# A change to a kernel

A Trainium2 kernel in raw Bass. Each change is traced through the code before it is run; then its result is given, and at the end why.

## The inputs

From the reference program:

~~~python
kernel_name = 'mk_early_fusion_embed_d1_tok_img768_r4_368948'
~~~

The reference program's inputs, by name, type and shape:

~~~text
x: float32 [4, 3, 224, 224]
x_txt: int32 [4, 512]
L0_tok_W: float32 [192, 768]
L0_tok_b: float32 [192]
L0_txt_basin_coords: float32 [32000, 64]
L0_txt_proj_w: float32 [192, 64]
L0_txt_norm_w: float32 [192]
L0_attn_time_decay: float32 [192]
L0_attn_time_first: float32 [192]
L0_attn_time_mix_k: float32 [1, 1, 192]
L0_attn_time_mix_v: float32 [1, 1, 192]
L0_attn_time_mix_r: float32 [1, 1, 192]
L0_attn_Wk: float32 [192, 192]
L0_attn_Wv: float32 [192, 192]
L0_attn_Wr: float32 [192, 192]
L0_attn_Wo: float32 [192, 192]
L0_ffn_Wg: float32 [192, 8]
L0_ffn_W1: float32 [8, 192, 384]
L0_ffn_b1: float32 [8, 384]
L0_ffn_W2: float32 [8, 384, 192]
L0_ffn_b2: float32 [8, 192]
~~~

## The kernel

This version passes the check below. Parts that the changes do not touch are left out, as marked.

~~~python
import concourse.bass as bass
from concourse import mybir
from contextlib import ExitStack
B, CH, HW, PATCH = 4, 3, 224, 16
D, PD, BASIN, VOCAB = 192, CH * PATCH * PATCH, 64, 32000
NP_, NT = (HW // PATCH) ** 2, 512
T = NP_ + NT
E, H = 8, 384
DA, DB = 128, D - 128
PAIR = 2
ROUNDS = B // PAIR
KP, KH, MOVE = PD // 128, H // 128, T // 2
TILES = [(0, NP_ // 2), (NP_ // 2, NP_ // 2)] + [(NP_ + 128 * j, 128) for j in range(NT // 128)]
NTILE = len(TILES)
NIMG = NP_ // 2
K = 2
EXP_TILES = -(-PAIR * T // 128)
SLOT_TILES = (K * PAIR * T + E * 127) // 128
SLOTS = SLOT_TILES * ROUNDS * 128
EPS, LN_EPS, RMS_EPS, MAXNORM = 1e-15, 1e-5, 1e-8, 1.0 - 0.004
ZMAX = 1.0 - 1e-7
ROW = D + 2
NOWHERE = 65536.0
def build(nc, xp, tokw, tokb, ids, basin, projt, normw, chan, attwa, attwb,
          w1a, w1b, w2, b2, wga, wgb, out, slot_x, answers):
    fp32, i32, u32 = mybir.dt.float32, mybir.dt.int32, mybir.dt.uint32
    ALU, ACT, AX = mybir.AluOpType, mybir.ActivationFunctionType, mybir.AxisListType
    ctx = ExitStack()
    with ctx:
        def sb(name, shape, dt=fp32):
            return ctx.enter_context(nc.sbuf_tensor(name, shape, dt))
        def sem(name):
            return ctx.enter_context(nc.semaphore(name))
# ... lines 34 to 93 left out
        NALL, NSLOT = PAIR * NTILE, ROUNDS * SLOT_TILES
# ... lines 95 to 103 left out
        before = sb("before", [128, 128])
# ... lines 105 to 111 left out
        le = cnt[:].rearrange("p a e n -> p (a e n)")[:, 0:SLOT_TILES * E].rearrange("p (s e) -> p s e", e=E)
        emf = normw_s[:, 0:NSLOT]
        slot0 = sb("slot0", [128, 1])
        posf = spare[8].rearrange("p (k n) -> p k n", k=K)
        emap = sb("emap", [1, ROUNDS * SLOT_TILES], i32)
        pos = sb("pos", [128, ROUNDS, K * PAIR * NTILE], u32)
        prob_all = normw_s[:, NSLOT:NSLOT + ROUNDS * K * NALL].rearrange("p (i k n) -> p i k n", i=ROUNDS, k=K)
        def pairs_of(store, *widths):
            out, at = [], 0
            for w in widths:
                out.append([store[:, at + n * w:at + (n + 1) * w] for n in range(2)])
                at += 2 * w
            return out
        hid, yo = pairs_of(tokw_s[:].rearrange("p k d -> p (k d)"), H, D)
        hidt1 = sb("hidt1", [128, H])
# ... lines 127 to 130 left out
        NYG = K * PAIR * NTILE
        yg = [f[:, 0:NYG * D].rearrange("p (n k d) -> p n k d", k=K, d=D) for f in (xmf, kvrf)]
        NCLEAR = 5
        NZ = NSLOT // NCLEAR
        assert NZ * NCLEAR == NSLOT
        scr, scra = (dif.rearrange("p s t -> p (s t)")[:, at:at + D]
                     for at in (NZ * ROW, NZ * ROW + D))
        filler = dif.rearrange("p s t -> p (s t)")[:, 0:NZ * ROW]
        bank = [ctx.enter_context(nc.psum_tensor(f"bank{n}", [128, 512], fp32)) for n in range(8)]
# ... lines 140 to 158 left out
        x_in = [sem("x_in0"), sem("x_in1")]
        y_out = [sem("y_out0"), sem("y_out1")]
        w1_in, split_ready, xh_ready = sem("w1_in"), sem("split_ready"), sem("xh_ready")
        xt_mm, xt_ready, up_mm, hid_ready = sem("xt_mm"), sem("xt_ready"), sem("up_mm"), sem("hid_ready")
        ht_mm, ht_ready, down_mm, yo_ready = sem("ht_mm"), sem("ht_ready"), sem("down_mm"), sem("yo_ready")
        y_added = sem("y_added")
        carried, h_final = sem("carried"), sem("h_final")
        answers_in = [[sem(f"answers_in{i}{b}") for b in range(PAIR)] for i in range(ROUNDS)]
        IMG_T = [(b * NTILE + t, b * NP_ + t * NIMG) for b in range(B) for t in range(2)]
        TXT_T = [b * NTILE + 2 + j for b in range(B) for j in range(4)]
        ALL_T = [(b, t, *TILES[t]) for b in range(PAIR) for t in range(NTILE)]
        TRG = [(b, t0, t1, TILES[t0][0], sum(TILES[t][1] for t in range(t0, t1)))
               for b in range(PAIR) for t0, t1 in ((0, 4), (4, 6))]
        LN = 2
        NG = 2 * len(TRG)
        LANES = [0, 2, 1]
        KVR = [(m, LANES[at]) for m, at in ((0, 0), (0, 1), (1, 0), (2, 0), (0, 2), (1, 1), (2, 1), (1, 2), (2, 2))]
        NKVR = len(KVR) * 2
        W0, W1, W2, W3, W4 = 24, (24,20), 12, 8, 6
        UNROLL = 12
        LOAD_AT, STORE_AT = 36, 56
        ADD_AT = 46
        WITHIN, START, at = {}, 1, 1
        for where, n in (("sums", 10), ("project", 3), ("norm", 3), ("gate", 2), ("route", 2)):
            WITHIN[where] = range(at, at + n)
            at += n
        REST = at
        f32r = mybir.dt.float32r
        def r(ap):
            return ap.bitcast(f32r)
        block = ctx.enter_context(nc.Block())
        def hr(i, g, p):
            return h[0:p, i * NALL + g, :]
        def cleared(n):
            return slot_x[n * NZ * 128:(n + 1) * NZ * 128, :].rearrange("(p j) d -> p (j d)", p=128)
        def load_answers(eng, i, seqs):
            for par in range(2):
                eng.wait_ge(y_out[par], 16 * SLOT_TILES // 2 * (i + 1))
            for b in seqs:
                for t0, t1 in ((0, 2), (2, NTILE)):
                    (off, p), n = TILES[t0], t1 - t0
                    row = (i * PAIR + b) * T + off
                    src = answers[K * row:K * (row + n * p), :].rearrange("(t p k) d -> p t (k d)", p=p, k=K)
                    dst = yg[i][0:p, b * NTILE + t0:b * NTILE + t1].rearrange("p t k d -> p t (k d)")
                    eng.dma_start(dst, src).then_inc(answers_in[i][b], 16)
        def store_out(eng, i):
            eng.wait_ge(h_final, i + 1)
            for b in range(i * PAIR, (i + 1) * PAIR):
                for t0, t1 in ((0, 2), (2, NTILE)):
                    (off, p), n = TILES[t0], t1 - t0
                    dst = out[b:b + 1, off:off + n * p, :].rearrange("o (t p) d -> p (o t) d", p=p)
                    eng.dma_start(dst, h[0:p, b * NTILE + t0:b * NTILE + t1, :]).then_inc(out_done[i], 16)
        def gate_t(g):
            at = (0, 0, 0, TRG[1][4])[g]
            return bank[(0, 1, 2, 1)[g]][0:E, at:at + TRG[g][4]]
        TWOS = [(n, b, off, p) for n, (b, t, off, p) in enumerate(ALL_T) if n % 2 == 0]
        def h_two(i, n, p):
            return h[0:p, i * NALL + n:i * NALL + n + 2, :]
        def tr_place(g, cn):
            bk, at = ((0, 0), (1, 0), (2, 0), (2, 256))[g % 4]
            return bank[bk][:, at:at + cn]
        def two(j, p, ring):
            return bank[j % ring][0:p, 0:2 * D].rearrange("p (t d) -> p t d", t=2)
        @block.sync
        def _(sp):
            sp.dma_start(ids_s[:], ids).then_inc(ids_in, 16)
            for dst, src in ((tokw_s, tokw), (tokb_s, tokb.partition_broadcast(128)),
                             (normw_s, normw.partition_broadcast(128)), (projt_s, projt)):
                sp.dma_start(dst[:], src).then_inc(emb_w_in, 16)
            for dst, src in ((chan_s, chan), (attwa_s, attwa), (attwb_s, attwb)):
                sp.dma_start(dst[:], src).then_inc(att_w_in, 16)
            sp.wait_ge(rows_in, 16 * B * 4)
            for dst, src in ((w2_s, w2), (b2_s, b2), (wga_s, wga), (wgb_s, wgb)):
                sp.dma_start(dst[:], src).then_inc(ffn_w_in, 16)
            sp.wait_ge(filler_set, 1)
            for n in range(NCLEAR):
                sp.dma_start(cleared(n), filler).then_inc(filler_in, 16)
            sp.wait_ge(ys_ready, 3)
            sp.dma_start(w1raw[0], w1a).then_inc(w1_in, 16)
            sp.dma_start(w1raw[1][0:DB + 1], w1b).then_inc(w1_in, 16)
            def load(s, par, first=False):
                if not first:
                    sp.wait_ge(xt_ready, s - 1)
                sp.dma_start(xin[par], slot_x[bass.ds(s * 128, 128), :]).then_inc(x_in[par], 16)
            def loads(lo, hi):
                with sp.Fori(lo // 2, hi // 2) as q:
                    for par in range(2):
                        load(q * 2 + par, par)
            sp.wait_ge(scattered, 16 * NYG)
            load(0, 0, first=True)
            load(1, 1, first=True)
            load(2, 0)
            load(3, 1)
            loads(4, SLOT_TILES)
            sp.wait_ge(scattered, 16 * NYG * ROUNDS)
            loads(SLOT_TILES, LOAD_AT)
            load_answers(sp, 0, range(PAIR))
            loads(LOAD_AT, STORE_AT)
            store_out(sp, 0)
            loads(STORE_AT, NSLOT)
            for b in range(PAIR):
                load_answers(sp, ROUNDS - 1, [b])
            store_out(sp, ROUNDS - 1)
            for i in range(ROUNDS):
                sp.wait_ge(out_done[i], 16 * 2 * PAIR)
        @block.gpsimd
        def _(pool):
            nc.gpsimd.memset(ones[:], 1.0).then_inc(pool_c, 1)
            nc.gpsimd.memset(ident[:], 0.0).then_inc(pool_c, 1)
            nc.gpsimd.iota(eiota[:], [[1, E]], base=0, channel_multiplier=0,
                           allow_small_or_imprecise_dtypes=True).then_inc(pool_c, 1)
            pool.wait_ge(pool_c, 3)
            nc.gpsimd.affine_select(out=ident[:], in_=ident[:], compare_op=ALU.not_equal, fill=1.0, base=0,
                                    pattern=[[-1, 128]], channel_multiplier=1).then_inc(pool_c, 1)
            pool.wait_ge(idc_ready, 1)
            for j in range(B * 4):
                nc.gpsimd.indirect_dma_start(
                    out=rows[:, j, :], out_offset=None, in_=basin,
                    in_offset=bass.IndirectOffsetOnAxis(ap=idc[:, j:j + 1], axis=0)).then_inc(rows_in, 16)
            nc.gpsimd.memset(filler, NOWHERE).then_inc(filler_set, 1)
            nc.gpsimd.memset(all1[:], 1.0).then_inc(pool_c, 1)
            nc.gpsimd.memset(vmask[:], 1.0).then_inc(pool_c, 1)
            nc.gpsimd.iota(thr[:], [[128, EXP_TILES]], base=0, channel_multiplier=0,
                           allow_small_or_imprecise_dtypes=True).then_inc(pool_c, 1)
            nc.gpsimd.iota(siota[:], [[1, SLOT_TILES]], base=0, channel_multiplier=0,
                           allow_small_or_imprecise_dtypes=True).then_inc(pool_c, 1)
            pool.wait_ge(pool_c, 8)
            nc.gpsimd.affine_select(out=before[:], in_=all1[:], compare_op=ALU.is_gt, fill=0.0, base=0,
                                    pattern=[[1, 128]], channel_multiplier=-1).then_inc(pool_c, 1)
            for b in range(PAIR):
                for t0, n in ((0, 2), (2, NT // 128)):
                    nc.gpsimd.iota(place[:, b * NTILE + t0:b * NTILE + t0 + n], [[K * TILES[t0][1], n]],
                                   base=K * (b * T + TILES[t0][0]), channel_multiplier=K,
                                   allow_small_or_imprecise_dtypes=True).then_inc(pool_c, 1)
                cols = vmask[:, b * NTILE:b * NTILE + 2]
                nc.gpsimd.affine_select(out=cols, in_=cols, compare_op=ALU.is_gt, fill=0.0, base=NIMG,
                                        pattern=[[0, 2]], channel_multiplier=-1).then_inc(pool_c, 1)
            def scatter_rows(i, lo, hi):
                pool.wait_ge(pos_ready, i + 1)
                for n in range(lo, hi):
                    c, p = n % K * NALL + n // K, ALL_T[n // K][3]
                    nc.gpsimd.indirect_dma_start(
                        out=slot_x, out_offset=bass.IndirectOffsetOnAxis(ap=pos[0:p, i, c:c + 1], axis=0),
                        in_=nrm2[0:p, n // K, :], in_offset=None).then_inc(scattered, 16)
            def scatter_answers(s, par, col):
                pool.wait_ge(yo_ready, s + 1)
                if not isinstance(s, int):
                    pool.wait_ge(carried, s - first_in_loop + 1)
                    nc.gpsimd.tensor_tensor(carry[:], ones[0:1, :], ones[0:1, :], op=ALU.mult).then_inc(carried, 1)
                nc.gpsimd.indirect_dma_start(
                    out=answers, out_offset=bass.IndirectOffsetOnAxis(ap=dest[:, col:col + 1], axis=0),
                    in_=yo[par], in_offset=None, bounds_check=K * B * T - 1, oob_is_err=False).then_inc(y_out[par], 16)
            early = 4
            for i in range(ROUNDS):
                for at, l in enumerate(LANES):
                    g, (_, old, _, now) = i * 3 + at, exl[at % 2]
                    if i == ROUNDS - 1 and at == 2:
                        for s in range(early):
                            scatter_answers(s, s % 2, s % 4)
# ... lines 318 to 321 left out
                    nc.gpsimd.tensor_tensor(num[at % 2], old, psc[:, 0:T], op=ALU.mult).then_inc(num_parts, 1)
                    pool.wait_ge(num_parts, 2 * g + 2)
                    nc.gpsimd.tensor_tensor(num[at % 2], num[at % 2], nu2[:, l, :], op=ALU.add).then_inc(num_ready, 1)
                if i == 0:
                    pool.wait_ge(filler_in, 16 * NCLEAR)
                    scatter_rows(i, 0, NYG)
            done = WITHIN["route"][0] - 1
            for s in range(early, done):
                scatter_answers(s, s % 2, s % 4)
            for n in range(0, NYG, 3):
                scatter_rows(1, n, n + 3)
                scatter_answers(done, done % 2, done % 4)
                done += 1
            assert done <= SLOT_TILES - 2
            turns, first_in_loop = (NSLOT - done) // 4, done
            nc.gpsimd.memset(carry[:], 0.0).then_inc(carried, 1)
            with pool.Fori(0, turns) as q:
                for u in range(4):
                    scatter_answers(q * 4 + done + u, (done + u) % 2, (done + u) % 4)
            for s in range(done + 4 * turns, NSLOT):
                scatter_answers(s, s % 2, s % 4)
        @block.scalar
        def _(act):
            def gelu(s, par, first=False):
                act.wait_ge(up_mm, s + 1)
                if not first:
                    act.wait_ge(ht_mm, s - 1)
                nc.scalar.activation(hid[par], bank[5][:, 0:H], ACT.Gelu).then_inc(hid_ready, 1)
            def answer(s, par, first=False):
                act.wait_ge(down_mm, s + 1)
                if not first:
                    act.wait_ge(y_out[par], s * 8 - 8 * par)
                nc.scalar.activation(yo[par], bank[7][:, par * D:par * D + D], ACT.Copy).then_inc(yo_ready, 1)
            def x_high(s, par, first=False):
                act.wait_ge(xt_mm, s + 1)
                if not first:
                    act.wait_ge(up_mm, s - 1)
                at = par * 256
                nc.scalar.activation(r(xth[:, par]), bank[4][:, at:at + 128], ACT.Copy)
                nc.scalar.activation(r(xbh[0:DB, par]), bank[4][0:DB, at + 128:at + 256], ACT.Copy).then_inc(xh_ready, 1)
            def slot_step(s, par, next_up=True, next_x=True):
                answer(s - 1, 1 - par, first=isinstance(s, int) and s <= 2)
                if next_up:
                    gelu(s + 1, 1 - par)
                if next_x:
                    x_high(s + 2, par)
            def slot_steps(where):
                for s in WITHIN[where]:
                    slot_step(s, s % 2)
            for n in range(ROUNDS):
                cols = slice(n * PAIR * NP_, (n + 1) * PAIR * NP_)
                act.dma_start(xp_s[:, :, cols], xp[:, :, cols]).then_inc(xp_in[n], 16)
            for n in range(ROUNDS):
                cols = slice(n * PAIR * NP_, (n + 1) * PAIR * NP_)
                act.wait_ge(xp_in[n], 16)
                nc.scalar.activation(xsq[:, :, cols], xp_s[:, :, cols], ACT.Square).then_inc(xsq_ready, 1)
            for q in range(2 * B):
                act.wait_ge(img_sb, q + 1)
                if q:
                    act.wait_ge(img_S, q)
                nc.scalar.activation(scra[0:NIMG, :], mx[0:NIMG, q, 0:D], ACT.Square,
                                     accum_out=st[:, 1, q:q + 1]).then_inc(img_S, 1)
                if q in (3, 4):
                    for g in (2 * q - 6, 2 * q - 5):
                        act.wait_ge(rowt_mm, g + 1)
                        nc.scalar.activation(rowt[:, 4 * g:4 * g + 4, :], bank[2 + g % 2][0:BASIN, :].rearrange(
                            "p (j n) -> p j n", j=4), ACT.Copy).then_inc(rowt_ready, 1)
            act.wait_ge(img_S, 2 * B)
            act.wait_ge(a_vec, 1)
            nc.scalar.activation(st[:, 2:4, :], st[:, 0:2, :], ACT.Sqrt).then_inc(a_act, 1)
            act.wait_ge(a_vec, 2)
            nc.scalar.activation(st[:, 8, :], st[:, 7, :], ACT.Ln).then_inc(a_act, 1)
            act.wait_ge(a_vec, 3)
            nc.scalar.activation(st[:, 10, :], st[:, 9, :], ACT.Tanh, scale=0.5).then_inc(a_act, 1)
            for j in range(B * 4):
                act.wait_ge(emb_sb, j // 2 + 1)
                if j:
                    act.wait_ge(ss_ready, j)
                nc.scalar.activation(scra, h[:, TXT_T[j], :], ACT.Square, accum_out=ss[:, j:j + 1]).then_inc(ss_ready, 1)
            act.wait_ge(ss_ready, B * 4)
            nc.scalar.activation(rin[:], ss[:], ACT.Sqrt, scale=1.0 / D, bias=eps_s[:, 1:2]).then_inc(rms_ready, 1)
            for q in range(2 * B):
                act.wait_ge(sum_ready, q + 1)
                act.wait_ge(img_S, 2 * B + q)
                nc.scalar.activation(scra[0:NIMG, :], h[0:NIMG, IMG_T[q][0], :], ACT.Square,
                                     accum_out=st[:, 20, q:q + 1]).then_inc(img_S, 1)
            act.wait_ge(img_S, 4 * B)
            nc.scalar.activation(st[:, 21, :], st[:, 20, :], ACT.Sqrt).then_inc(a_act, 1)
            for i in range(ROUNDS):
                within = i == ROUNDS - 1
                def deviations(n, b):
                    act.wait_ge(var_ready, (i * LN + n) * PAIR + b + 1)
                    these = slice(b * NTILE, (b + 1) * NTILE)
                    nc.scalar.activation(rstd[:, these], mv[:, these, 1], ACT.Sqrt, bias=eps_s[:, 0:1]).then_inc(std_ready, 1)
                def transposed(n, b, dst):
                    for g in range(4 * b, 4 * b + 4):
                        act.wait_ge(tr_mm, (i * LN + n) * NG + (g + 2 if g % 4 == 2 else g + 1))
                        _, _, _, c0, cn = TRG[g // 2]
                        nc.scalar.activation(dst(b, g % 2, c0, cn), tr_place(g, cn)[0:DA if g % 2 == 0 else DB],
                                             ACT.Copy).then_inc(tr_done, 1)
                for b in range(PAIR):
                    deviations(0, b)
                for b in range(PAIR):
                    transposed(0, b, lambda b, part, c0, cn:
                               x3[:, b, 1 + c0:1 + c0 + cn] if part == 0 else
                               x3[DB * b:DB * b + DB, 2, 1 + c0:1 + c0 + cn])
                act.wait_ge(tr_done, (i * LN + 1) * NG)
                act.wait_ge(vec_c, 3)
                for m in range(3):
                    for l in range(3):
                        n = m * 3 + l
                        if n >= 2:
                            act.wait_ge(xm_ready, i * 9 + n - 1)
                        nc.scalar.activation(zb[n % 2], x3[:, l, 0:T], ACT.Copy,
                                             scale=unmix[:, 2 + m, l // 2:l // 2 + 1]).then_inc(z_ready, 1)
                def evacuate(first, last):
                    for n in range(2 * first, 2 * last):
                        m, l = KVR[n // 2]
                        half = n % 2 * MOVE
                        act.wait_ge(kvr_mm, i * NKVR + n + 1)
                        nc.scalar.activation(kvr[:, m, l, half:half + MOVE], bank[n % 8][:, 0:MOVE],
                                             ACT.Exp if m == 2 else ACT.Copy,
                                             scale=-1.0 if m == 2 else 1.0).then_inc(kvr_ready, 1)
                def exponentials(at):
                    g = i * 3 + at
                    if at == 2:
                        act.wait_ge(ys_ready, g - 1)
                    if at == 1:
                        act.wait_ge(kvr_mm, i * NKVR + 16)
                    for n, (s, sign) in enumerate(((0, 1.0), (2, -1.0), (1, 1.0), (3, -1.0))):
                        dst = exl[at % 2][s]
                        act.wait_ge(dif_ready, g + 1)
                        nc.scalar.activation(dst, dif[:, 2 * (at % 2) + s % 2, :], ACT.Relu, scale=sign)\
                            .then_inc(relu_ready, 1)
                        act.wait_ge(relu_ready, g * 4 + n + 1)
                        nc.scalar.activation(dst, dst, ACT.Exp, scale=-1.0).then_inc(ex_ready, 1)
                evacuate(0, 2)
                exponentials(0)
                evacuate(2, 5)
                exponentials(1)
                evacuate(5, 9)
                exponentials(2)
                if within:
                    x_high(0, 0, first=True)
                    x_high(1, 1, first=True)
                    gelu(0, 0, first=True)
                    gelu(1, 1, first=True)
                    x_high(2, 0)
                    slot_steps("sums")
                for b in range(PAIR):
                    deviations(1, b)
                for b, where in enumerate(("project", "norm")):
                    if within:
                        slot_steps(where)
                    transposed(1, b, lambda b, part, c0, cn: (na if part == 0 else nb)[:, b, c0:c0 + cn])
                if within:
                    slot_steps("gate")
                act.wait_ge(gap_ready, i + 1)
                nc.scalar.activation(pr[:, 1, :], pr[:, 0, :], ACT.Exp).then_inc(e2_ready, 1)
                if within:
                    slot_steps("route")
                for g, (b, _, _, c0, cn) in enumerate(TRG):
                    act.wait_ge(gt_mm, (i + 1) * len(TRG))
                    nc.scalar.activation(gatet[:, b, c0:c0 + cn], gate_t(g), ACT.Copy).then_inc(gt_ready, 1)
            rest = (NSLOT - 2 - REST) // 2
            with act.Fori(0, rest) as q:
                for u in range(2):
                    slot_step(q * 2 + REST + u, (REST + u) % 2)
            for s in range(REST + 2 * rest, NSLOT):
                slot_step(s, s % 2, next_up=s < NSLOT - 1, next_x=s < NSLOT - 2)
            answer(NSLOT - 1, (NSLOT - 1) % 2)
        @block.tensor
        def _(pe):
            def transpose_x(s, par):
                pe.wait_ge(x_in[par], s * 8 + 16 - 8 * par)
                at = par * 256
                nc.tensor.transpose(bank[4][:, at:at + 128], xin[par][:, 0:DA], ident[:])
                nc.tensor.transpose(bank[4][0:DB, at + 128:at + 256], xin[par][:, DA:D], ident[:]).then_inc(xt_mm, 1)
            def up(s, par, e):
                pe.wait_ge(xt_ready, s + 1)
                xh, xl, one = xth[:, par], xtl[:, par], xbh[0:DB + 1, par]
                parts = ((xh, w1ah), (xl, w1ah), (xh, w1al), (one, w1bh), (xbl[0:DB, par], w1bh[0:DB]), (one, w1bl))
                for n, (x, w) in enumerate(parts):
                    last = nc.tensor.matmul(bank[5][:, 0:H], r(x), r(w[:, bass.ds(e, 1), :].rearrange("p o n -> p (o n)")),
                                            start=(n == 0), stop=(n == len(parts) - 1))
                last.then_inc(up_mm, 1)
            def transpose_h(s, par):
                pe.wait_ge(hid_ready, s + 1)
                for j in range(KH):
                    last = nc.tensor.transpose(bank[6][:, 128 * j:128 * j + 128],
                                               hid[par][:, 128 * j:128 * j + 128], ident[:])
                last.then_inc(ht_mm, 1)
            def down(s, par, e, first=False):
                pe.wait_ge(ht_ready, s + 1)
                if not first:
                    pe.wait_ge(yo_ready, s)
                for j in range(KH):
                    last = nc.tensor.matmul(bank[7][:, par * D:par * D + D], hidt[par][:, 128 * j:128 * j + 128],
                                            w2_s[:, bass.ds(e, 1), j, :].rearrange("p o n -> p (o n)"),
                                            start=(j == 0), stop=(j == KH - 1))
                last.then_inc(down_mm, 1)
            def expert(s):
                return pe.value_load(emap[0:1, bass.ds(s, 1)], min_val=0, max_val=E - 1)
            def slot_step(s, par, next_up=True, next_x=True):
                e_down = expert(s - 1)
                e_up = expert(s + 1) if next_up else None
                down(s - 1, 1 - par, e_down, first=isinstance(s, int) and s == 1)
                transpose_h(s, par)
                if next_up:
                    up(s + 1, 1 - par, e_up)
                if next_x:
                    transpose_x(s + 2, par)
            def slot_steps(where):
                for s in WITHIN[where]:
                    slot_step(s, s % 2)
            def keep_busy(n):
                for _ in range(n):
                    nc.tensor.matmul(bank[4][:, 0:128], ident[:], ident[:], start=True, stop=True)
            pe.wait_ge(pool_c, 4)
            keep_busy(W0)
            pe.wait_ge(emb_w_in, 16 * 4)
            def rows_transposed(lo, hi):
                pe.wait_ge(rows_in, 16 * B * 4)
                for g in range(lo, hi):
                    if g >= 2:
                        pe.wait_ge(rowt_ready, g - 1)
                    for j in range(4):
                        last = nc.tensor.transpose(bank[2 + g % 2][0:BASIN, 128 * j:128 * j + 128],
                                                   rows[:, 4 * g + j, :], ident[:])
                    last.then_inc(rowt_mm, 1)
            def projected(lo, hi):
                for j in range(lo, hi):
                    pe.wait_ge(rowt_ready, j // 4 + 1)
                    if j >= 8 and j % 2 == 0:
                        pe.wait_ge(emb_sb, j // 2 - 3)
                    last = nc.tensor.matmul(bank[4 + j // 2 % 4][:, (j % 2) * D:(j % 2) * D + D], rowt[:, j, :],
                                            projt_s[:], start=True, stop=True)
                    if j % 2:
                        last.then_inc(emb_mm, 1)
            for q in range(2 * B):
                pe.wait_ge(xp_in[q // 4], 16)
                if q >= 2:
                    pe.wait_ge(img_sb, q - 1)
                c0 = IMG_T[q][1]
                for k in range(KP):
                    nc.tensor.matmul(bank[q % 2][0:NIMG, 0:D], xp_s[:, k, c0:c0 + NIMG], tokw_s[:, k, :],
                                     start=(k == 0), stop=(k == KP - 1))
                pe.wait_ge(xss_ready, q // 4 + 1)
                nc.tensor.matmul(bank[q % 2][0:NIMG, D:D + 1], xss[:, c0:c0 + NIMG], ones[:],
                                 start=True, stop=True).then_inc(img_mm, 1)
                if q in (3, 4):
                    rows_transposed(2 * (q - 3), 2 * (q - 2))
                if q in (5, 6):
                    projected(8 * (q - 5), 8 * (q - 4))
            for i in range(ROUNDS):
                within = i == ROUNDS - 1
                def transposes(n, b):
                    for g in range(4 * b, 4 * b + 4):
                        _, t0, t1, c0, cn = TRG[g // 2]
                        f0, fn = (0, DA) if g % 2 == 0 else (DA, DB)
                        if g >= 4 and g % 4 != 3:
                            pe.wait_ge(tr_done, (i * LN + n) * NG + (4 if g % 4 == 2 else g - 3))
                        for t in range(t0, t1):
                            if g % 2 == 0:
                                pe.wait_ge(nrm_ready, (i * LN + n) * NALL + b * NTILE + t + 1)
                            off, p = TILES[t]
                            last = nc.tensor.transpose(tr_place(g, cn)[0:fn, off - c0:off - c0 + p],
                                                       (nrm, nrm2)[n][0:p, b * NTILE + t, f0:f0 + fn], ident[0:p, 0:p])
                        last.then_inc(tr_mm, 1)
                if i == 0:
                    pe.wait_ge(emb_sb, 2 * B)
                    pe.wait_ge(a_act, 4)
                keep_busy(W1[i])
                transposes(0, 0)
                transposes(0, 1)
                keep_busy(W2)
                pe.wait_ge(att_w_in, 16 * 3)
                for n in range(NKVR):
                    (m, l), half = KVR[n // 2], n % 2
                    pe.wait_ge(xm_ready, i * 9 + 3 * m + 3)
                    if n >= 8:
                        pe.wait_ge(kvr_ready, i * NKVR + n - 7)
                    cols = slice(half * MOVE, half * MOVE + MOVE)
                    outs = [(l, 0, DA, 0)] if l < 2 else [(b, DA, D, DB * b) for b in range(PAIR)]
                    for b, o0, o1, at in outs:
                        dst = bank[n % 8][at:at + o1 - o0, 0:MOVE]
                        nc.tensor.matmul(dst, attwa_s[:, m, o0:o1], xm[:, m, b, cols], start=True, stop=False)
                        last = nc.tensor.matmul(dst, attwb_s[DB * b:DB * b + DB, m, o0:o1],
                                                xm[DB * b:DB * b + DB, m, 2, cols], start=False, stop=True)
                    last.then_inc(kvr_mm, 1)
                pe.wait_ge(kvr_ready, (i + 1) * NKVR)
                if within:
                    pe.wait_ge(emap_ready, ROUNDS - 1)
                    pe.wait_ge(split_ready, 1)
                    transpose_x(0, 0)
                    up(0, 0, expert(0))
                    transpose_x(1, 1)
                    transpose_h(0, 0)
                    up(1, 1, expert(1))
                    transpose_x(2, 0)
                    slot_steps("sums")
                else:
                    pe.wait_ge(psc_ready, (i + 1) * 3)
                    keep_busy(W3)
                for j, (n, b, off, p) in enumerate(TWOS):
                    pe.wait_ge(ys_ready, i * 3 + 2 + b)
                    if j >= 4:
                        pe.wait_ge(o_added, i * len(TWOS) + j - 3)
                    for t in range(2):
                        dst, tok = two(j, p, 4)[:, t, :], slice(off + t * p, off + t * p + p)
                        nc.tensor.matmul(dst, ys[:, b, tok], attwa_s[:, 3, :], start=True, stop=False)
                        last = nc.tensor.matmul(dst, ys[DB * b:DB * b + DB, 2, tok], attwb_s[DB * b:DB * b + DB, 3, :],
                                                start=False, stop=True)
                    last.then_inc(o_mm, 1)
                pe.wait_ge(ffn_w_in, 16 * 4)
                for b, where in enumerate(("project", "norm")):
                    if within:
                        slot_steps(where)
                    pe.wait_ge(o_added, (i + 1) * len(TWOS))
                    transposes(1, b)
                    pe.wait_ge(tr_done, (i * LN + 1) * NG + 4 * (b + 1))
                    for t, (off, p) in enumerate(TILES):
                        at = E * (b * NTILE + t)
                        dst = bank[3][0:p, at:at + E]
                        nc.tensor.matmul(dst, na[:, b, off:off + p], wga_s[:], start=True, stop=False)
                        last = nc.tensor.matmul(dst, nb[:, b, off:off + p], wgb_s[:], start=False, stop=True)
                last.then_inc(gate_mm, 1)
                if within:
                    slot_steps("gate")
                else:
                    keep_busy(W4)
                pe.wait_ge(mask_ready, i + 1)
                flat = rmask[:].rearrange("p e n -> p (e n)")
                nc.tensor.matmul(bank[3][:, 0:E * NALL], before[:], flat, start=True, stop=True)
                nc.tensor.matmul(bank[3][:, E * NALL:2 * E * NALL], all1[:], flat, start=True, stop=True)\
                    .then_inc(rank_mm, 1)
                pe.wait_ge(gate_ready, i + 1)
                for g, (b, t0, t1, c0, _) in enumerate(TRG):
                    for t in range(t0, t1):
                        off, p = TILES[t]
                        last = nc.tensor.transpose(gate_t(g)[:, off - c0:off - c0 + p],
                                                   gate[0:p, b * NTILE + t, :], ident[0:p, 0:p])
                    last.then_inc(gt_mm, 1)
                if within:
                    slot_steps("route")
                pe.wait_ge(gt_ready, (i + 1) * len(TRG))
                for j, (n, b, off, p) in enumerate(TWOS):
                    if j >= 3:
                        pe.wait_ge(bias_added, i * len(TWOS) + j - 2)
                    for t in range(2):
                        last = nc.tensor.matmul(two(j, p, 3)[:, t, :], gatet[:, b, off + t * p:off + t * p + p], b2_s[:],
                                                start=True, stop=True)
                    last.then_inc(bias_mm, 1)
            pe.wait_ge(emap_ready, ROUNDS)
            turns = (NSLOT - 2 - REST) // UNROLL
            with pe.Fori(0, turns) as q:
                for u in range(UNROLL):
                    slot_step(q * UNROLL + REST + u, (REST + u) % 2)
            for s in range(REST + turns * UNROLL, NSLOT):
                slot_step(s, s % 2, next_up=s < NSLOT - 1, next_x=s < NSLOT - 2)
            down(NSLOT - 1, (NSLOT - 1) % 2, expert(NSLOT - 1))
        @block.vector
        def _(dve):
            V = nc.vector
            steps = [0]
            def link(ins):
                steps[0] += 1
                ins.then_inc(vec, 1)
                dve.wait_ge(vec, steps[0])
            def x_out(s, par, s4=None):
                dve.wait_ge(xh_ready, s + 1)
                if not isinstance(s, int) or s >= 4:
                    dve.wait_ge(y_out[par], 8 * s - 16 - 8 * par)
                if s4 is None:
                    s4 = s % 4
                V.scalar_tensor_tensor(dest[:, s4:s4 + 1], xin[par][:, D + 1:D + 2], emf[:, bass.ds(s, 1)],
                                       xin[par][:, D:D + 1], op0=ALU.is_equal, op1=ALU.add)
                at = par * 256
                V.tensor_tensor(r(xtl[:, par]), bank[4][:, at:at + 128], xth[:, par], op=ALU.subtract)
                V.tensor_tensor(r(xbl[0:DB, par]), bank[4][0:DB, at + 128:at + 256], xbh[0:DB, par],
                                op=ALU.subtract).then_inc(xt_ready, 1)
            def h_out(s, par, first=False):
                dve.wait_ge(ht_mm, s + 1)
                if not first:
                    dve.wait_ge(down_mm, s - 1)
                V.tensor_copy(hidt[par], bank[6][:, 0:H]).then_inc(ht_ready, 1)
            def slot_step(s, par, next_s4=None, next_x=True):
                h_out(s, par, first=isinstance(s, int) and s < 2)
                if next_x:
                    x_out(s + 2, par, next_s4)
            def slot_steps(where, lo=0, hi=None):
                for s in WITHIN[where][lo:hi]:
                    slot_step(s, s % 2)
            V.memset(x3[:, :, 0:1], 0.0)
            V.memset(xbh[DB:DB + 1], 1.0)
            V.memset(slot0[:], 0.0)
            V.memset(psc[:, 0:1], 0.0)
            V.memset(qsc[:, 0:1], 0.0)
            V.memset(sc[:], 0.0)
            V.memset(mv[:], 1.0)
            V.memset(eps_s[:, 0:1], LN_EPS)
            V.memset(eps_s[:, 1:2], RMS_EPS).then_inc(vec_c, 1)
            dve.wait_ge(ids_in, 16)
# ... lines 725 to 737 left out
            for q in range(2 * B):
# ... lines 739 to 743 left out
                V.tensor_reduce(st[:, 5, q:q + 1], mx[0:NIMG, q, 0:D], axis=AX.X, op=ALU.max,
                                apply_absolute_value=True)
                if q in (5, 6):
                    for g in range(4 * (q - 5), 4 * (q - 4)):
# ... lines 748 to 751 left out
            def row(n):
                return st[:, n, :]
            V.tensor_copy(row(0), mx[0:NIMG, :, D]).then_inc(a_vec, 1)
            dve.wait_ge(att_w_in, 16 * 3)
# ... lines 756 to 797 left out
            for q, (g, _) in enumerate(IMG_T):
                last = V.tensor_scalar(h[0:NIMG, g, :], b_img, st[:, 16, q:q + 1], None, op0=ALU.mult)
            link(last)
            for q, (g, _) in enumerate(IMG_T):
# ... lines 802 to 806 left out
            def scale_words(i):
                for j in range(i * PAIR * 4, (i + 1) * PAIR * 4):
                    g = TXT_T[j]
                    last = V.scalar_tensor_tensor(h[:, g, :], h[:, g, :], rin[:, j:j + 1], normw_s[:],
                                                  op0=ALU.mult, op1=ALU.mult)
                return last
            scale_words(0)
            dve.wait_ge(a_act, 4)
# ... lines 815 to 817 left out
            def project_patches(i):
                for q in range(i * PAIR * 2, (i + 1) * PAIR * 2):
                    g = IMG_T[q][0]
                    last = V.tensor_scalar(h[0:NIMG, g, :], h[0:NIMG, g, :], st[:, 22, q:q + 1], None, op0=ALU.mult)
                return last
            link(project_patches(0))
            dve.wait_ge(pool_c, 11 + 2 * PAIR)
            for i in range(ROUNDS):
                within = i == ROUNDS - 1
                def statistics(n, b):
                    these = [(b * NTILE + t, p) for t, (_, p) in enumerate(TILES)]
                    for g, p in these:
                        last = V.bn_stats(bn[0:p, g, :], hr(i, g, p))
                    link(last)
                    for g, p in these:
                        last = V.bn_aggr(mv[0:p, g, :], bn[0:p, g, :])
                    last.then_inc(var_ready, 1)
                def normalize(n, b):
                    dve.wait_ge(std_ready, (i * LN + n) * PAIR + b + 1)
                    link(V.reciprocal(rstd[:, b * NTILE:(b + 1) * NTILE], rstd[:, b * NTILE:(b + 1) * NTILE]))
                    for t, (_, p) in enumerate(TILES):
                        g = b * NTILE + t
                        V.tensor_scalar((nrm, nrm2)[n][0:p, g, 0:D], hr(i, g, p), mv[0:p, g, 0:1], rstd[0:p, g:g + 1],
                                        op0=ALU.subtract, op1=ALU.mult).then_inc(nrm_ready, 1)
# ... lines 842 to 856 left out
                def got(m, l):
                    dve.wait_ge(kvr_ready, i * NKVR + 2 * KVR.index((m, l)) + 2)
                def differences(at):
                    l = LANES[at]
                    k, w, u = kvr[:, 0, l, :], chan_s[:, 0, l // 2:l // 2 + 1], chan_s[:, 1, l // 2:l // 2 + 1]
                    got(0, l)
                    if at:
                        dve.wait_ge(dif_ready, i * 3 + at)
                    link(V.tensor_tensor_scan(osc[:, 1:T + 1], w.to_broadcast([128, T]), k, -1e38,
                                              op0=ALU.add, op1=ALU.max))
                    V.scalar_tensor_tensor(dif[:, 2 * (at % 2), :], osc[:, 0:T], w, k, op0=ALU.add, op1=ALU.subtract)
                    V.scalar_tensor_tensor(dif[:, 2 * (at % 2) + 1, :], k, u, osc[:, 0:T], op0=ALU.add, op1=ALU.subtract)\
                        .then_inc(dif_ready, 1)
                def sums(at, between=lambda: None):
                    l, g, (wkv, old, decay, now) = LANES[at], i * 3 + at, exl[at % 2]
                    got(1, l)
# ... lines 873 to 900 left out
                if within:
                    P1, P2 = 1, 1
                    todo = [lambda: None] * P1 + [lambda: (x_out(0, 0), x_out(1, 1))]
                    todo += [lambda: None] * P2 + [lambda: (h_out(0, 0, first=True), x_out(2, 0))]
                    todo += [lambda n=n: slot_steps("sums", n, n + 1) for n in range(len(WITHIN["sums"]))]
                    sums(1, between=lambda: todo.pop(0)() if todo else None)
                    sums(2, between=lambda: todo.pop(0)() if todo else None)
                    while todo:
                        todo.pop(0)()
                else:
                    sums(1)
                    sums(2)
# ... lines 913 to 969 left out
                def flat(ap):
                    return ap.rearrange("p e n -> p (e n)")
                total, sums_, slot, prod = (cnt[:, n] for n in range(4))
                link(V.tensor_copy(flat(total), bank[3][:, E * NALL:2 * E * NALL]))
# ... lines 974 to 984 left out
                link(V.scalar_tensor_tensor(per_e[:, 4, :], per_e[:, 3, :], 128.0, sums_[:, :, 0],
                                            op0=ALU.mult, op1=ALU.subtract))
                link(V.tensor_scalar(per_e[:, 4, :], per_e[:, 4, :], slot0[:], None, op0=ALU.add))
                link(V.tensor_tensor(flat(slot), flat(sums_), bank[3][:, 0:E * NALL], op=ALU.add))
                link(V.tensor_tensor(slot, slot, per_e[:, 4, :].rearrange("p (e o) -> p e o", o=1).to_broadcast(both),
# ... lines 990 to 1009 left out
            def add_answers(i, k, b):
                dve.wait_ge(answers_in[i][b], 16 * 2)
                for t in range(NTILE):
                    n, p = b * NTILE + t, TILES[t][1]
                    if k:
                        dve.wait_ge(y_added, (i * PAIR + b) * K * NTILE + NTILE)
                    V.scalar_tensor_tensor(hr(i, n, p), yg[i][0:p, n, K - 1 - k, :], prob_all[0:p, i, k, n:n + 1],
                                           hr(i, n, p), op0=ALU.mult, op1=ALU.add).then_inc(y_added, 1)
            def finish(i):
                dve.wait_ge(y_added, (i + 1) * K * NALL)
                V.memset(slot0[:], 0.0).then_inc(h_final, 1)
            def slot_loop(lo, hi):
                turns = (hi - lo) // 8
                if turns:
                    with dve.Fori(0, turns) as q:
                        for u in range(8):
                            slot_step(q * 8 + lo + u, (lo + u) % 2, (lo + u + 2) % 4)
                for s in range(lo + 8 * turns, hi):
                    slot_step(s, s % 2)
            at = REST
            for n, s in enumerate((ADD_AT, ADD_AT + 2, ADD_AT + 4, ADD_AT + 6)):
                slot_loop(at, s)
                at = s
                add_answers(0, n % K, n // K)
            finish(0)
            slot_loop(at, NSLOT - 2)
            slot_step(NSLOT - 2, 0, next_x=False)
            slot_step(NSLOT - 1, 1, next_x=False)
            for n in range(K * PAIR):
                add_answers(ROUNDS - 1, n % K, n // K)
            finish(ROUNDS - 1)
_INS = [("xp", (128, KP, B * NP_)), ("tokw", (128, KP, D)), ("tokb", (D,)), ("ids", (128, B * 4)),
# ... lines 1042 to 1044 left out
def kernel(x, x_txt, L0_tok_W, L0_tok_b, L0_txt_basin_coords, L0_txt_proj_w, L0_txt_norm_w,
# ... lines 1046 to 1057 left out
    data = {
# ... lines 1059 to 1067 left out
        "w1a": w1[:, :DA].transpose(1, 0, 2),
        "w1b": np.concatenate([w1[:, DA:], np.asarray(L0_ffn_b1)[:, None]], axis=1).transpose(1, 0, 2),
        "w2": w2.reshape(E, KH, 128, D).transpose(2, 0, 1, 3),
        "b2": np.asarray(L0_ffn_b2),
# ... lines 1072 to 1075 left out
    for name, shape in _INS:
# ... lines 1077 to 1079 left out
        args.append(nc.dram_tensor(name, a.shape, mybir.dt.from_np(a.dtype), kind="ExternalInput").ap())
    args.append(nc.dram_tensor("out", (B, T, D), mybir.dt.float32, kind="ExternalOutput").ap())
    for name, shape in (("slot_x", (SLOTS, ROW)), ("answers", (K * B * T, D))):
        args.append(nc.dram_tensor(name, shape, mybir.dt.float32, kind="Internal").ap())
    build(nc, *args)
    r = run_bass_kernel_spmd(nc, [arrays], core_ids=[0])
    return r.results[0]["out"]
~~~

## The check

Each version is built for the chip and then run in the instruction-level simulator with its race detector on. The run must end, and the outputs must be finite and agree with the reference within bounds. A version can fail by a data race, a semaphore race, a deadlock, NaN or inf, wrong values, a read of memory that it has not written, or a refusal by the build. The simulator fills memory that was never written with NaN and refuses most reads of bytes that still belong to an earlier tile.

## Change 1, to the kernel above

~~~diff
--- before.py
+++ after.py
@@ -361,10 +361,10 @@
                 nc.scalar.activation(r(xbh[0:DB, par]), bank[4][0:DB, at + 128:at + 256], ACT.Copy).then_inc(xh_ready, 1)
             def slot_step(s, par, next_up=True, next_x=True):
                 answer(s - 1, 1 - par, first=isinstance(s, int) and s <= 2)
+                if next_x:
+                    x_high(s + 2, par)
                 if next_up:
                     gelu(s + 1, 1 - par)
-                if next_x:
-                    x_high(s + 2, par)
             def slot_steps(where):
                 for s in WITHIN[where]:
                     slot_step(s, s % 2)
@@ -465,8 +465,8 @@
                     x_high(0, 0, first=True)
                     x_high(1, 1, first=True)
                     gelu(0, 0, first=True)
+                    x_high(2, 0)
                     gelu(1, 1, first=True)
-                    x_high(2, 0)
                     slot_steps("sums")
                 for b in range(PAIR):
                     deviations(1, b)
@@ -522,18 +522,19 @@
                 last.then_inc(down_mm, 1)
             def expert(s):
                 return pe.value_load(emap[0:1, bass.ds(s, 1)], min_val=0, max_val=E - 1)
-            def slot_step(s, par, next_up=True, next_x=True):
-                e_down = expert(s - 1)
-                e_up = expert(s + 1) if next_up else None
-                down(s - 1, 1 - par, e_down, first=isinstance(s, int) and s == 1)
+            def slot_step(s, par, e, next_up=True, next_x=True, next_e=True):
+                down(s - 1, 1 - par, e[0], first=isinstance(s, int) and s == 1)
+                e_next = expert(s + 2) if next_e else None
                 transpose_h(s, par)
-                if next_up:
-                    up(s + 1, 1 - par, e_up)
                 if next_x:
                     transpose_x(s + 2, par)
+                if next_up:
+                    up(s + 1, 1 - par, e[2])
+                return e[1], e[2], e_next
             def slot_steps(where):
+                e = [expert(s + d) for s in WITHIN[where][:1] for d in (-1, 0, 1)]
                 for s in WITHIN[where]:
-                    slot_step(s, s % 2)
+                    e = slot_step(s, s % 2, e, next_e=s != WITHIN[where][-1])
             def keep_busy(n):
                 for _ in range(n):
                     nc.tensor.matmul(bank[4][:, 0:128], ident[:], ident[:], start=True, stop=True)
@@ -617,8 +618,8 @@
                     up(0, 0, expert(0))
                     transpose_x(1, 1)
                     transpose_h(0, 0)
+                    transpose_x(2, 0)
                     up(1, 1, expert(1))
-                    transpose_x(2, 0)
                     slot_steps("sums")
                 else:
                     pe.wait_ge(psc_ready, (i + 1) * 3)
@@ -675,11 +676,14 @@
             pe.wait_ge(emap_ready, ROUNDS)
             turns = (NSLOT - 2 - REST) // UNROLL
             with pe.Fori(0, turns) as q:
+                e = [expert(q * UNROLL + REST + d) for d in (-1, 0, 1)]
                 for u in range(UNROLL):
-                    slot_step(q * UNROLL + REST + u, (REST + u) % 2)
-            for s in range(REST + turns * UNROLL, NSLOT):
-                slot_step(s, s % 2, next_up=s < NSLOT - 1, next_x=s < NSLOT - 2)
-            down(NSLOT - 1, (NSLOT - 1) % 2, expert(NSLOT - 1))
+                    e = slot_step(q * UNROLL + REST + u, (REST + u) % 2, e, next_e=u < UNROLL - 1)
+            first = REST + turns * UNROLL
+            e = [expert(first + d) for d in (-1, 0, 1)]
+            for s in range(first, NSLOT):
+                e = slot_step(s, s % 2, e, next_up=s < NSLOT - 1, next_x=s < NSLOT - 2, next_e=s < NSLOT - 2)
+            down(NSLOT - 1, (NSLOT - 1) % 2, e[0])
         @block.vector
         def _(dve):
             V = nc.vector
~~~

### Trace

1. The hunks in order.
   - ACT `slot_step`: `x_high(s + 2, par)` moves ahead of `gelu(s + 1, 1 - par)`. It touches bank 4, bank 5, `xth`, `xbh`, `hid`, `xh_ready`, `hid_ready`.
   - ACT prelude: `x_high(2, 0)` moves ahead of `gelu(1, 1)`.
   - PE `slot_step`: `transpose_x(s + 2, par)` (bank 4, `xt_mm`) moves ahead of `up(s + 1, 1 - par, ...)` (bank 5, `up_mm`). Expert numbers are carried in `e`, and each step loads `expert(s + 2)`.
   - PE `slot_steps`: three expert numbers are loaded on entry.
   - PE prelude: `transpose_x(2, 0)` moves ahead of `up(1, 1, ...)`.
   - PE loop and tail: `e` is seeded per trip and at `first`. The last `down` uses `e[0]`.

2. Constants. T = 196 + 512 = 708. SLOT_TILES = (2·2·708 + 8·127)//128 = 3848//128 = 30, so NSLOT = 60. `WITHIN` covers 10+3+3+2+2 = 20 slots, so REST = 21. PE turns = (60−2−21)//12 = 3, and `first` = 57.

3. Does each step use the right expert? On entry to step s, `e` = (s−1, s, s+1). `down(s - 1)` takes `e[0]` and `up(s + 1)` takes `e[2]`. The return is (s, s+1, s+2).
   - "sums": s = 1 seeds (0, 1, 2). The last, s = 10, has `next_e` false, and `e[2]` still holds expert 11. "project" reseeds at 11.
   - Loop: q = 0 seeds (20, 21, 22). At u = 11, s = 32, and `e[2]` is expert 33. q = 1 seeds (32, 33, 34).
   - Tail: s = 57 seeds (56, 57, 58) and loads expert 59. s = 58 uses 57 and 59 and returns (58, 59, None). s = 59 uses `e[0]` = 58 and has no `up`. It returns 59 first, which is what `down(59)` needs.

   Nothing reads `None`. Before round 1's map exists, the highest index read is 21, below 30, and `pe.wait_ge(emap_ready, ROUNDS - 1)` stands before it. The expert carry closes.

4. Can the new order deadlock? For a general s, PE runs `down(s-1)`, `transpose_h(s)`, `transpose_x(s+2)`, `up(s+1)`. `transpose_x(s+2)` needs `load(s+2)`, which waits `xt_ready` ≥ s+1, that is `x_out(s)`. That needs `x_high(s)`, an earlier ACT instruction. ACT's `x_high(s+2)` waits `xt_mm` ≥ s+3, which PE now posts before `up(s+1)`, and `up_mm` ≥ s+1, which is `up(s)` from the previous step. `gelu(s+1)` then waits `up(s+1)`, which waits `x_out(s+1)`. On DVE that follows `h_out(s-1)`, which needs `transpose_h(s-1)` and `down(s-3)`. No arrow points back, and ACT and PE were swapped together. No cycle appears in the printed lines.

5. SBUF buffers.
   - `xth[par]`: `x_high(s+2)` overwrites what `up(s)` and `x_out(s)` read. `act.wait_ge(up_mm, s - 1)`, called with s+2, waits for s+1, so `up(s)` is complete. `up(s)` itself waited `xt_ready` ≥ s+1.
   - `xtl[par]`: `x_out(s+2)` waits `xh_ready` ≥ s+3, which carries the same fact.
   - `xin[par]`: `load(s+2)` waits for `x_out(s)`, which is behind `transpose_x(s)`.

   These close.

6. Banks 5, 6 and 7. `up(s+1)` overwrites bank 5 after `gelu(s)` read it, and `transpose_h(s)` waits `hid_ready` ≥ s+1 ahead of it on PE. `transpose_h(s)` overwrites bank 6, and `down(s-1)` waited `ht_ready` ≥ s, so `h_out(s-1)` is done. On bank 7, `down(s)` waits `yo_ready` ≥ s, so the answer from the other half is out first. All three are unchanged.

7. Bank 4. It holds both parities, at columns 0–255 and 256–511, in one 2 KiB bank. Which readers of slot s+1's half are finished when `transpose_x(s+2)` writes the other half? In the old order `up(s+1)` came first with `pe.wait_ge(xt_ready, s + 1)` evaluated at s+1, so `xt_ready` ≥ s+2. Both ACT's and DVE's reads of slot s+1 were then over, and bank 4 was strictly serial. The new order puts that wait after the transposes.

8. Do the remaining waits replace it? Taking the ones in front of `transpose_x(s+2)`:
   - `x_in[par]` full for slot s+2: its load needs only `xt_ready` ≥ s+1, that is `x_out(s)`.
   - `down(s-1)`: `ht_ready` ≥ s, that is `h_out(s-1)`. DVE's order is `h_out(s-1)` and then `x_out(s+1)`, so this stops one call short. `yo_ready` ≥ s−1 is `answer(s-2)`.
   - `transpose_h(s)`: `hid_ready` ≥ s+1, that is `gelu(s)`. With the new ACT order `x_high(s+1)` sits before `gelu(s)`, and ScalarE is a strict FIFO, so ACT's read appears covered.

   DVE's `x_out(s+1)` is covered by none of them.

9. First instance by hand. PE runs `transpose_x(1, 1)`, `transpose_h(0, 0)`, `transpose_x(2, 0)`. The last needs `x_in[0]` = 32, whose load waits `xt_ready` ≥ 1 (`x_out(0)`), and `hid_ready` ≥ 1 (`gelu(0)`). DVE's `x_out(1, 1)` reads `bank[4][:, 256:384]` and `bank[4][0:DB, 384:512]`, and only posts `xt_ready` = 2. PE's write covers `bank[4][:, 0:128]` and `bank[4][0:64, 128:256]`. The columns are disjoint, but the bank is the same and all four quadrants overlap, with no order.

10. Middle instance, s = 30 in the loop. `transpose_x(32, 0)` writes bank 4 while `x_out(31, 1)` may still be waiting at `dve.wait_ge(y_out[par], 8 * s - 16 - 8 * par)` = 248−16−8 = 224, a scatter's completion. Nothing on PE waits for that scatter, so a late scatter puts the DVE reads directly on top of the transposes. Near the end, `transpose_x(59, 1)` against `x_out(58, 0)` has the same form.

11. A second pair. ACT's `x_high(s+2)` waits `xt_mm` ≥ s+3 and `up_mm` ≥ s+1, and neither implies `x_out(s+1)`. ScalarE's read of one half of bank 4 and VectorE's read of the other are therefore unordered too. The Trainium skill's PSUM page says any two different engines on one bank and quadrant at once raise a collision, reads against reads and disjoint columns included, and that guarding must be by bank × quadrant and not by address.

12. Could the values go wrong without the collision? The bytes written are slot s+2's half, whose old readers are done by step 8. A bytes-only view finds nothing stale, and the fault is purely the shared bank. The left-out part of `sums` decides when the early DVE calls run, but it cannot add a wait to PE's printed stream.

13. Weighing. Expert indices, SBUF reuse, banks 5 to 7 and progress all hold. Bank 4 lost its only PE-side wait on DVE's read of the other parity, first between `transpose_x(2, 0)` and `x_out(1, 1)`, and then at most slots. The missing order is certain, while actual overlap in time depends on the schedule. The forecast is a PSUM bank conflict reported as a data race. What doubt remains is whether a given schedule lets DVE finish first.

Verdict before the run: it fails with a data race (chance of passing: 21 in 100).

### Result

The version failed with a data race.

~~~text
PsumBankConflict: PSUM bank conflict (core 0): PE WRITE(bank4) and the earlier DVE READ(bank4) both use PSUM bank 4, partitions 0-31, and nothing orders them: the earlier instruction is DVE instruction #421 and engine PE is only synchronized with DVE instructions through #418.
Prior Instruction I-5141 : DVE TensorTensor out=[dt.float32r@xbl_set+128:[[256, 64], [1, 128]]] in=[dt.float32@bank4_set+384:[[512, 64], [1, 128]], dt.float32@xbh_set+128:[[256, 64], [1, 128]]] op=AluOpType.subtract  update:S[xt_ready]++1
Current Instruction I-2017 :  PE Matmult wait:S[x_in0]>=32 out=[dt.float32@bank4_set:[[512, 128], [1, 128]]] in=[dt.float32@ident_set:[[128, 128], [1, 128]], dt.float32@rows_set:[[1024, 128], [1, 128]]] start_tensor_calc=True stop_tensor_calc=True is_transpose=True tile_size=(128, 128) tile_position=(0, 0) 
~~~

## Trying a fix

Steps 7 to 9 found this fault: DVE #421 is `x_out(1, 1)` reading `bank4_set+384`, PE I-2017 is `transpose_x(2, 0)` held only by `x_in0` >= 32. `transpose_x(s)` must itself wait for `xt_ready` >= s; placed in the helper, that wait covers prelude, phases, loop and tail.

~~~diff
--- before.py
+++ after.py
@@ -494,4 +494,5 @@
         def _(pe):
             def transpose_x(s, par):
+                pe.wait_ge(xt_ready, s)
                 pe.wait_ge(x_in[par], s * 8 + 16 - 8 * par)
                 at = par * 256
~~~

Slot s is transposed only after `x_out(s - 1)`, itself behind `x_high(s - 1)`. Step 11's pair closes too, since `x_high(s)` waits `xt_mm`. `x_out(s)` cannot raise `xt_ready` until that transpose is done, so the count stays ordered. For s = 0 the wait is empty. No cycle appears: the old `up(s - 1)` made the same wait there, and `x_out(s - 1)` needs only earlier PE work. Another fault hidden behind the first is the remaining risk. Chance of passing: 90 in 100.

The patched version passed the check.

The run confirms the added wait; the patched version was not run on a chip. It cures the fault and keeps the transposes ahead of `up`. It gives up overlap of `transpose_x(s + 2)` with `x_out(s + 1)`. "held only by `x_in0` >= 32" is too narrow: `hid_ready` >= 1 also stands in front. So is "needs only earlier PE work": `x_out` waits on `xh_ready` and, from slot 4, `y_out`.

## Why change 1 failed

The deciding rule is the Trainium skill's PSUM page: engines are kept apart by bank × quadrant, whatever the columns. Before the change, the `pe.wait_ge(xt_ready, s + 1)` inside `up(s + 1)` stood ahead of `transpose_x(s + 2)` and kept them apart. A chip is exposed as well: on overlap that page gives `PSUM_COLLISION`, status 1004 and wrong data in the colliding read. How often they overlap was not run.

The trace in hindsight. The forecast before the first run was right. Step 9 decided it by naming the very pair reported, after steps 7 and 8 found the lost wait. Step 10's 224 also holds: it is 14 scatters of 16 on the odd parity, and nothing PE has waited for by `transpose_x(32, 0)` covers the last of them, slot 27's.

The result settles step 13's doubt: the checker objects to the missing order and needs no overlap in time. Step 11's second pair, ACT's `x_high(s + 2)` against DVE's `x_out(s + 1)`, is real in the failing version but not in the message. The patched version lacks it, since `xt_mm` >= s + 3 now comes after `x_out(s + 1)`.

To carry over. When a PSUM access is moved ahead of a wait, check which accesses by other engines to the same bank and quadrant that wait had covered, whatever their columns, and count whether the waits still in front reach the last of them.
